# A change to a kernel

A Trainium2 kernel in raw Bass. Each change is traced through the code before it is run; then its result is given, and at the end why.

## The inputs

From the reference program:

~~~python
kernel_name = 'mk_cond_seq_d4_seqx_r4_57fb8c'
~~~

The reference program's inputs, by name, type and shape:

~~~text
x: float32 [2, 1024, 256]
cond_1024: float32 [2, 256]
L0_cond_Wm: float32 [256, 1536]
L0_cond_bm: float32 [1536]
L0_cond_Lam_re: float32 [64]
L0_cond_Lam_im: float32 [64]
L0_cond_B_re: float32 [64, 256]
L0_cond_B_im: float32 [64, 256]
L0_cond_C_re: float32 [256, 64]
L0_cond_C_im: float32 [256, 64]
L0_cond_D_diag: float32 [256]
L0_cond_log_step: float32 [64]
L0_cond_Wc: float32 [256, 512]
L0_cond_bc: float32 [512]
L0_cond_W1: float32 [256, 1024]
L0_cond_b1: float32 [1024]
L0_cond_W2: float32 [1024, 256]
L0_cond_b2: float32 [256]
L1_cond_norm1_w: float32 [256]
L1_cond_film1_w: float32 [256, 512]
L1_cond_film1_b: float32 [512]
L1_cond_q_w: float32 [256, 256]
L1_cond_q_b: float32 [256]
L1_cond_k_w: float32 [256, 256]
L1_cond_k_b: float32 [256]
L1_cond_v_w: float32 [256, 256]
L1_cond_v_b: float32 [256]
L1_cond_proj_w: float32 [256, 256]
L1_cond_proj_b: float32 [256]
L1_cond_norm2_w: float32 [256]
L1_cond_film2_w: float32 [256, 512]
L1_cond_film2_b: float32 [512]
L1_cond_mlp_w1: float32 [256, 1024]
L1_cond_mlp_b1: float32 [1024]
L1_cond_mlp_w2: float32 [1024, 256]
L1_cond_mlp_b2: float32 [256]
L2_cond_ln_g: float32 [256]
L2_cond_ln_b: float32 [256]
L2_cond_W1: float32 [256, 256]
L2_cond_b1: float32 [256]
L2_cond_W2: float32 [256, 8192]
L2_cond_b2: float32 [8192]
L3_cond_ln_g: float32 [256]
L3_cond_ln_b: float32 [256]
L3_cond_Wg: float32 [256, 256]
L3_cond_bg: float32 [256]
L3_cond_Wb: float32 [256, 256]
L3_cond_bb: float32 [256]
L3_cond_Wqkv: float32 [768, 256]
L3_cond_bqkv: float32 [768]
L3_cond_Wp: float32 [256, 256]
L3_cond_bp: float32 [256]
L3_cond_W1: float32 [1024, 256]
L3_cond_b1: float32 [1024]
L3_cond_W2: float32 [256, 1024]
L3_cond_b2: float32 [256]
~~~

## The kernel

This version passes the check below. Parts that the changes do not touch are left out, as marked.

~~~python
from contextlib import ExitStack
import numpy as np
import concourse.bass as bass
from concourse import mybir
F32 = mybir.dt.float32
BF16 = mybir.dt.bfloat16
F32R = mybir.dt.float32r
I32 = mybir.dt.int32
ALU = mybir.AluOpType
ACT = mybir.ActivationFunctionType
AX_X = mybir.AxisListType.X
P = 128
B, T, D = 2, 1024, 256
KB = D // P
NT = T // P
HALF = 512
NC = T // HALF
TPC = HALF // P
TWO = NT // 2
# ... lines 20 to 22 left out
HEADS, HD = 16, 16
GH = 4
NG = HEADS // GH
# ... lines 26 to 34 left out
JJ = GH // NROW
# ... lines 36 to 39 left out
UNIT = GH * TPC
NUNIT = B * NG * NC
NMAX = NUNIT * UNIT
NSTEP = NUNIT * NT
LEAD = UNIT + 10
# ... lines 45 to 47 left out
NEB = 3
# ... lines 49 to 64 left out
NTILE = NC * NF
LAG = 4
NLEAD = 5
def mlps(layer, turn, between, after):
    order, ups = [(turn, 0)], 0
    for d in range(B * NTILE):
        more = list(between.get(d, []))
        while ups < min(B * NTILE, d + 1 + LAG + max(0, 2 - d % NF if d else 0)):
            order += more[:1] + [(f"u{layer}", ups)]
            more = more[1:]
            if ups == NTILE - 1:
                order.append((turn, 1))
            ups += 1
        order += more + [(f"d{layer}", d)] + after.get(d, [])
    return order
def weave(*lists):
    return [x for n in range(max(map(len, lists))) for one in lists for x in one[n:n + 1]]
assert NLCH == 8 and TWO == P // GCOL
SCHED = [("nr", 0), ("nn", 0), ("gk", 0), ("ba", 0), ("n0", 0), ("sx", 1), ("bu", 0), ("gg", 0), ("sq", 1), ("cg", 0), ("as", 0), ("bu", 1), ("gr", 0), ("gg", 1),
         ("an", 0), ("nn", 1), ("ya", 0), ("n0", 1), ("ad", 0), ("gc", 0), ("cg", 1), ("y0", 0), ("yn", 0), ("ad", 1), ("bu", 2),
         ("ad", 2), ("ws", 0), ("bu", 3), ("yn", 1), ("gk", 1), ("lr", 0), ("bg", 0), ("ma", 0), ("ya", 1), ("lr", 1),
         ("y0", 1), ("mb", 0)]
FIRST = mlps(0, "m", {0: [None, ("ws", 1), ("yn", 2), ("yn", 3), None, ("lr", 2)], 4: [("lr", 3)], 6: [("gb", 0)],
                      8: [None, None, None, ("lr", 4)], 11: [("lr", 5)], 13: [("lr", 6)], 16: [None, None, None, ("lr", 7)]},
             {NTILE - 1: [("h0", 0)], B * NTILE - 6: [("wt", 0)], B * NTILE - 5: [("wh", 0)], B * NTILE - 4: [("wv", 0)],
              B * NTILE - 3: [("n1", 0)]})
SCHED += FIRST[1:] + [("h0", 1)]
SCHED += [("qk", 0), ("lb", 0), ("att", 0), ("az", 0), ("n1", 1), ("ao", 0), ("qk", 1), ("pr", 0), ("pn", 0),
          ("att", 1), ("ws", 2), ("az", 1)]
SECOND = mlps(1, "n2", {0: [None, ("pr", 1), ("pn", 1)]},
              {NTILE - 3: [("w3", 0)], NTILE: [("x2", 0)], NTILE + 1: [("a1", 0)], NTILE + 2: [("g", 0)], NTILE + 3: [("a2", 0)], NTILE + 4: [("f2", 0)],
               NTILE + 5: [("fn", 0)], NTILE + 7: [("n3", 0)], NTILE + 9: [("qk3", 0), ("qk3", 1)],
# ... lines 97 to 105 stand in the diff
SOLO = turn_step(NUNIT - 1) + 1
# ... lines 107 to 117 stand in the diff
AFTER[SOLO + TWO + 1] += [("hd", NUNIT - 2)]
AFTER[SOLO + TWO + 2] = [("hx", NUNIT - 2), ("p3a", TWO - 1)]
AFTER[SOLO + TWO + 3] = [("p3", TWO - 1), ("st", 1), ("ea", 1), ("eb", 1)]
AFTER[SOLO + TWO + 4] = [("p3a", TWO), ("p3", TWO)]
AFTER[SOLO + TWO + 5] = [("p3a", TWO + 1), ("p3", TWO + 1), ("st", NC), ("ea", NC)]
assert max(AFTER) < NSTEP - 1 and SOLO + TWO > NT * (NUNIT - 1)
for n in range(NSTEP):
    SCHED += [("step", n)] + AFTER.get(n, [])
SCHED += [("p3k", 2 * TWO - 1), ("hd", NUNIT - 1), ("hx", NUNIT - 1), ("eb", NC)]
SCHED += [(part, TWO + j) for j in range(TWO // NC, TWO) for part in ("p3a", "p3")]
SCHED += [("st", NC + 1), ("end", 1), ("ea", NC + 1), ("eb", NC + 1)]
def turned(b, stage):
    return [(b, stage, h, k) for h in range(NC) for k in range(KB)]
def attention(stage):
    if stage == "att":
        jobs = [("v", 0), ("s", 0), ("s", 1)] + [("v", j) for j in range(1, TWO)]
        for t in range(NT - 1):
            jobs += [("t", t)] + [("s", t + 2)] * (t + 2 < NT) + [("o", t - 2)] * (t >= 2)
            jobs += [(("hs", "hn")[t], 0)] if t < 2 else []
        return jobs
    return [("o", NT - 3), ("t", NT - 1)] if stage == "az" else [("o", NT - 2), ("o", NT - 1)]
def y0_tiles(stage):
    return range(TWO // NC) if stage == "ya" else range(TWO // NC, TWO)
def act_jobs(stage, b):
    if stage in ("n0", "m", "n1", "n2", "x2", "n3"):
        return turned(b, stage)
    if stage in ("ma", "mb"):
        return turned(b, "m")[:KB] if stage == "ma" else turned(b, "m")[KB:]
    if stage == "ad":
        return [(0, "ad", b)]
    if stage in ("gg", "ba", "gr", "gc", "gk", "lr"):
        return [(b, stage)]
# ... lines 150 to 163 left out
    if stage == "qk3":
# ... lines 165 to 167 left out
        return [(b, "qk3", side, c, k)]
    if stage == "v3":
        b, j = divmod(b, TWO)
        return [(b, "v3", j)]
    if stage in ("a1", "a2", "bt", "bm"):
        return [(b, stage)]
    if stage == "f2":
        return [(b, "f2", j) for j in range(TWO)]
# ... lines 176 to 178 left out
def dve_jobs(stage, b):
# ... lines 180 to 182 left out
    if stage == "p3a":
        return [(b // TWO, "p3", b % TWO)]
    if stage in ("hd", "hx"):
# ... lines 186 to 191 left out
def max_jobs(stage, n):
    if stage == "mx":
        return [("max", n)]
    if stage == "step":
        turn = [("turn", TURN[n])] if n in TURN else []
        return turn + [("max", LEAD + 2 * n + i) for i in range(2) if LEAD + 2 * n + i < NMAX]
    return [("turn", n)] if stage == "tm" else []
def number(jobs_of):
    jobs = [j for stage, b in SCHED for j in jobs_of(stage, b)]
    return {j: n for n, j in enumerate(jobs)}
def order(*stages):
    return {x: n for n, x in enumerate(x for x in SCHED if x[0] in stages)}
def evacuations(jobs):
    seen, out = [0, 0], []
    for _, tag, *_ in jobs:
        by_dve = int(tag in ("ad", "gc", "wt", "wv", "q", "k", "v1", "p", "o", "f2", "bt", "bm"))
# ... lines 208 to 210 left out
def build(nc, I, out):
    AJ, DJ, SJ, MJ = number(act_jobs), number(dve_jobs), number(split_jobs), number(max_jobs)
    AE = evacuations(AJ)
    NORM = order("n0", "y0", "h0", "pr", "f2", "end")
    BY_DVE = {x: n for n, x in enumerate(x for x in NORM if x != ("n0", 1))}
    PRE = order("y0", "h0", "pr", "f2")
    NORMED = order("h0", "pr", "f2")
    halves_done = [("nn", b, h) for tag, b in SCHED if tag == "nn" for h in range(NC)]
    halves_done += [("yn", *divmod(part, NC)) for tag, part in SCHED if tag == "yn"]
    FIRSTN_HALF = {x: n + 1 for n, x in enumerate(halves_done)}
    ctx = ExitStack()
    with ctx:
        def sb(name, shape, dt=F32):
            return ctx.enter_context(nc.sbuf_tensor(name, shape, dt))
        def sem(name):
            return ctx.enter_context(nc.semaphore(name))
        with ExitStack() as halves:
            def half(name, n):
                return halves.enter_context(nc.sbuf_tensor(name, [P, n], F32R))
# ... lines 230 to 233 left out
        with ExitStack() as rounded:
            def at(name, start, shape):
                n = int(np.prod(shape[1:]))
                with ExitStack() as room:
                    if start:
                        room.enter_context(nc.sbuf_tensor(f"BEFORE_{name}", [P, start], F32))
                    return room.enter_context(nc.sbuf_tensor(name, shape, F32R))
# ... lines 241 to 246 left out
            NMT = at("NMT", C20, [UNIT, NPART, P])
# ... lines 248 to 252 left out
            WQH = at("WQH", C20 + T // 2, [P, 3, KB, D])
# ... lines 254 to 259 left out
        R = sb("R", [P, 20736])
        X = sb("X", [P, B, NT, D])
# ... lines 262 to 301 left out
        NMX = sb("NMX", [P, 2, NC, UNIT])
        NMC = sb("NMC", [P, UNIT])
        RC = sb("RC", [P, UNIT])
# ... lines 305 to 342 left out
        XTR = XSR[:, :].rearrange("p (b k t) -> p b k t", b=B, k=KB)
# ... lines 344 to 352 left out
        PB = R[:, 12288:16384].rearrange("p (s j q) -> p s j q", s=2, j=GH)
        VP = [a.rearrange("p (t h c) -> p t h c", t=NT, h=HEADS)
              for a in (R[:, 8192:12288], W12[:, :, :].rearrange("p w n -> p (w n)"))]
        SUMS, HN = S2[:, 0:HALF], S2[:, HALF:2 * HALF]
        RS, RSR = (C2[:, NPART * P + 32 + i * UNIT:NPART * P + 32 + (i + 1) * UNIT] for i in range(2))
        X3 = [[XH0[:, :, :], XTR[:, 0]], [XH1[:, :, :], XTR[:, 1]]]
        W3 = [WQH, WQL]
# ... lines 360 to 364 left out
        PA = ctx.enter_context(nc.psum_tensor("PA", [P, 4, HALF], F32))
        PD = ctx.enter_context(nc.psum_tensor("PD", [P, 4, HALF], F32))
        PDF = PD[:, :, :].rearrange("p s q -> p (s q)").rearrange("p (s q) -> p s q", s=2)
        DR = nc.dram_tensor("qk_terms", [B, KB, 2, P, len(TERMS), T], F32, kind="Internal").ap()
        SUMD = nc.dram_tensor("row_sums", [GH, HALF], F32, kind="Internal").ap()
        RECD = nc.dram_tensor("row_reciprocals", [GH, HALF], F32, kind="Internal").ap()
# ... lines 371 to 419 left out
        s_afull = sem("act_bank_full")
# ... lines 421 to 423 left out
        s_dev = sem("dve_bank_evacuated")
# ... lines 425 to 456 left out
        s_mfull = sem("maxpass_full")
        s_mred = sem("maxpass_reduced")
        s_nmc = sem("negmax_joined")
        s_nmrow = [sem(f"negmax_rows{m % 4}") for m in range(4)]
        s_efull = sem("energy_full")
        s_exp3 = sem("probs3_ready")
# ... lines 463 to 476 left out
        def evacuated(e, *job):
            by_dve, n = AE[AJ[job]]
            e.wait_ge((s_aev, s_aevd)[by_dve], n)
# ... lines 480 to 483 left out
        def qk3_job(j):
            return act_jobs("qk3", j)[0]
        def store_parts(e, j):
            b, _, side, c, k = qk3_job(j)
# ... lines 488 to 495 left out
        def heads_out_stored(e, m):
            gg, c = divmod(m, NC)
            b, g = divmod(gg, NG)
            e.wait_ge(s_hin[b][c], 16 * GH * (g + 1))
        def run(engine_stages):
            for stage, b in SCHED:
# ... lines 502 to 505 left out
        def _(sp):
# ... lines 507 to 539 left out
            for n in range(NLCH + 2):
                if n < NLCH:
                    if n >= 2:
                        sp.wait_ge(s_afull, AJ[(n - 2, "lr")] + 1)
# ... lines 544 to 548 left out
                if n >= 2:
                    i = n - 2
                    evacuated(sp, i, "lr")
# ... lines 552 to 573 left out
            sp.wait_ge(s_afull, AJ[(1, "h0", NC - 1, NF - 1)] + 1)
# ... lines 575 to 581 left out
            def stack(upto):
                nonlocal loaded
                while loaded < upto:
                    gg = loaded
                    b, g = divmod(gg, NG)
                    k, r = g // (NG // KB), (g * GH * HD) % P
# ... lines 588 to 591 left out
                    for h in range(NROW):
                        for side in range(2):
                            rows = slice(h * HROW, h * HROW + KSTK)
                            sp.dma_start(STK[rows, slot(gg), side].bitcast(F32),
                                         DR[b, k, side, r:r + GH * HD].rearrange(
# ... lines 597 to 618 left out
            for m in range(NUNIT):
                gg, c = divmod(m, NC)
                sp.wait_ge(s_mred, MJ[("turn", m)] + 1)
# ... lines 622 to 638 left out
        def _(po):
# ... lines 640 to 718 left out
            def ada_rstd(_):
# ... lines 720 to 723 left out
            def gated_bias(_):
# ... lines 725 to 729 left out
            def last_norm_rows(_):
                po.wait_ge(s_ginl, 32)
                evacuated(po, 1, "gk")
# ... lines 733 to 751 left out
            def x2(b):
# ... lines 753 to 755 left out
            def v_padding(_):
                po.wait_ge(s_dfull, DJ[(1, "w21", NT - 1)] + 1)
                for a in range(B):
                    po.memset(VP[a][:, :, :, HD:2 * HD], 0.0).then_inc(s_vp, 1)
                    po.wait_ge(s_vp, 2 * a + 1)
                    po.memset(VP[a][:, :, :, HD:HD + 1], float(D) ** 0.5).then_inc(s_vp, 1)
            def qk3(j):
                high, low = parts(j)[:, 0], parts(j)[:, 1]
                evacuated(po, *qk3_job(j))
                po.tensor_tensor(low, low.bitcast(F32), high.bitcast(F32), ALU.subtract).then_inc(s_low3, 1)
            def heads_out(m):
# ... lines 767 to 772 left out
                po.dma_start(RS, SUMD.rearrange("j (a x) -> (j a) x", x=UNIT)).then_inc(s_sumin, 16)
                po.wait_ge(s_recip, m + 1)
                po.dma_start(RECD.rearrange("j (a x) -> (j a) x", x=UNIT), RSR).then_inc(s_recout, 16)
                po.wait_ge(s_recout, 16 * (m + 1))
                for j in range(GH):
# ... lines 778 to 780 left out
                po.wait_ge(s_recin, 16 * GH * (m + 1))
                po.tensor_tensor(HN, uo, SUMS, ALU.mult).then_inc(s_hn, 1)
                po.wait_ge(s_hn, m + 1)
                for j in range(GH):
                    k, r = divmod((g * GH + j) * HD, P)
                    po.dma_start(XT[r:r + HD, b, k, c * HALF:(c + 1) * HALF], HN[32 * j:32 * j + HD, :]
                                 ).then_inc(s_hin[b][c], 16)
            def step(n):
                m, kt = divmod(n, NT)
                if n == 0:
                    po.wait_ge(s_bp3, 1)
                    for b in range(B):
                        po.wait_ge(s_xn, (NORMED[("f2", b)] + 1) * NC)
                        for t in range(NT):
                            prebias(b, t, BC[:, BP3, :])
                if kt == 0 and 1 <= m < NUNIT - 1:
                    heads_out(m - 1)
            run({"nn": lambda b: None if b else first_rstd("n0", b), "sx": first_sums, "sq": first_squares, "bg": gated_bias, "as": ada_rstd, "gb": last_norm_rows, "bu": bu, "y0": lambda b: first_rstd("y0", b),
                 "d0": prebias_in_mlp(0, lambda b: BG[:, b, :]), "h0": normed("h0", 1e-6, rms=True), "att": att,
                 "pr": normed("pr", 1e-6, rms=True), "d1": prebias_in_mlp(1, lambda b: BC[:, MB2, :]), "x2": x2, "vp": v_padding,
                 "f2": normed("f2", 1e-5), "qk3": qk3, "step": step, "end": normed("end", 1e-5)})
        @block.scalar
        def _(act):
# ... lines 804 to 810 left out
            act.activation(COLB[:, :, :].rearrange("p n b -> p (n b)"), PD[:, 2, 0:NCB * B], ACT.Copy).then_inc(s_cbe, 1)
            seen = [0]
            def bank(*job):
                n = AJ[job]
                while AE[seen[0]][0]:
                    seen[0] += 1
                assert n == seen[0], (job, n, seen)
                seen[0] += 1
                act.wait_ge(s_afull, n + 1)
                return PA[:, n % 4, :]
            def full_bank(*job):
                n = AJ[job]
                act.wait_ge(s_afull, n + 1)
                return PA[:, n % 4, :]
# ... lines 825 to 833 left out
            def first_rows(_):
                n = GCOL * len(GROUPS[0])
                act.wait_ge(s_rowf, 1)
                act.activation(GR[0][0:n], PD[0:n, 0, :], ACT.Copy).then_inc(s_rowe, 1)
# ... lines 838 to 872 left out
            def high_weights(n):
                layer, w = divmod(n, 2)
                if layer == 0:
                    act.wait_ge(s_dfull, DJ[(w, "y0", TWO - 1)] + 1)
# ... lines 877 to 900 left out
            def last_weights(_):
                act.wait_ge(s_w3in, 32)
                act.wait_ge(s_sfull, B * NT)
                act.activation(WQH[:, :, :, :], WQ3[:, :, :, :], ACT.Copy).then_inc(s_w3high, 1)
            def last_tiles(b):
                for job in turned(b, "n3"):
                    _, _, h, k = job
                    o, q = bank(*job), P3 * KB + k
                    for dst in (X3[b][0], XT[:, b]):
# ... lines 910 to 912 left out
            def v3(j):
                b, j = divmod(j, TWO)
                if b == 0 and j == 0:
                    act.wait_ge(s_dfull, DJ[(1, "w21", NT - 1)] + 1)
                act.activation(VP[b][:, 2 * j:2 * j + 2, :, 0:HD],
                               bank(b, "v3", j).rearrange("p (t h d) -> p t h d", t=2, h=HEADS), ACT.Copy).then_inc(s_aev, 1)
# ... lines 919 to 936 left out
            def probs(b, t):
                act.wait_ge(s_nmax, b * NT + t + 1)
                act.activation(PX[:, t % 2, :], PDF[:, t % 2, :], ACT.Exp, bias=NMS[:, b, t:t + 1],
                               scale=float(D) ** -0.5, accum_out=SM[:, b, t:t + 1]).then_inc(s_exp1, 1)
            def probs_turned(b, t):
                for s in range(2):
                    act.activation(PTR[:, 0, t % NTURN, s * HALF:(s + 1) * HALF], full_bank(b, "p", t, s), ACT.Copy
                                   ).then_inc(s_ph, 1)
            def att(stage):
                def f(b):
                    for kind, t in attention(stage):
                        if kind == "s":
                            probs(b, t)
                        elif kind == "t":
                            probs_turned(b, t)
                return f
            def qk3(j):
                b, tag, side, c, k = qk3_job(j)
                if j >= NPARTS:
                    parts_stored(act, j - NPARTS)
                o = bank(b, tag, side, c, k)
                for dst in (parts(j)[:, 0], parts(j)[:, 1].bitcast(F32)):
                    i = act.activation(dst, o, ACT.Identity, bias=vec(("q3_b", "k3_b")[side], k))
                i.then_inc(s_aev, 1)
            def exp_table(_):
                act.activation(EONE[:, :], MHALF[:, 0:1], ACT.Exp)
            def rank_rows(tag, s):
                def f(b):
                    act.activation(Y8[:, s, :], bank(b, tag)[:, 0:QTOK], ACT.Copy).then_inc(s_aev, 1)
                return f
            def g(b):
# ... lines 968 to 973 stand in the diff
                    act.wait_ge(s_hn, m - 1)
# ... lines 975 to 990 stand in the diff
                 "gk": gate_rows("gk", 2), "gr": grouped_rows, "ba": state_maps, "lr": lr, "ad": hidden_rows, "n0": modulated("n0", PU),
                 "ma": modulated_tile("ma", PM, 0), "mb": modulated_tile("mb", PM, 0), "m": modulated_tile("m", PM, 0), "n1": modulated("n1", P1),
# ... lines 993 to 999 stand in the diff
            def row_columns(o, row):
                for k in range(KB):
                    m = pe.transpose(o[:, k * B:(k + 1) * B], row[:, k * P:(k + 1) * P], ident[0:B, 0:B])
                return m
            def cond_rows(o, g_):
                for k in range(KB):
                    for j, name in enumerate(GROUPS[g_]):
                        m = pe.matmul(o[GCOL * j:GCOL * (j + 1), :], CTX[:, k, :],
                                      WC[:, k, CW[name] * P:CW[name] * P + HALF], start=(k == 0), stop=(k == KB - 1))
                return m
            def cond_columns(o, g_):
                n = GCOL * len(GROUPS[g_])
                for i in range(HALF // P):
                    m = pe.transpose(o[:, i * n:(i + 1) * n], GR[g_][0:n, i * P:(i + 1) * P], ident[0:n, 0:n])
                return m
            def repeated_row(o, b, name, n):
                for k in range(KB):
                    m = pe.matmul(o, CTXB[:, b, k, :], WC[:, k, CW[name] * P:CW[name] * P + n], start=(k == 0), stop=(k == KB - 1))
                return m
            pe.wait_ge(s_const, 3)
            pe.wait_ge(s_rin, 16)
            for n in range(NCB):
                m = pe.transpose(PD[:, 2, n * B:(n + 1) * B], ROWS[:, n * P:(n + 1) * P], ident[0:B, 0:B])
            m.then_inc(s_cbf, 1)
            pe.wait_ge(s_tin, 16)
            pe.wait_ge(s_win[0], 32)
            cond_rows(PD[:, 0, :], 0).then_inc(s_rowf, 1)
            def first_columns(_):
                pe.wait_ge(s_rowe, 1)
                cond_columns(PD[:, 3, :], 0).then_inc(s_colf, 1)
            def d_banks_free():
                pe.wait_ge(s_cole, 1)
                pe.wait_ge(s_cbe, 1)
            def gates(b):
# ... lines 1034 to 1037 left out
                repeated_row(o[:, D:2 * D], b, "gate_ff", D).then_inc(s_afull, 1)
            def last_rows(b):
                if b == 0:
                    pe.wait_ge(s_ctxb, 1)
                repeated_row(abank(b, "gk"), b, "gamma", HALF).then_inc(s_afull, 1)
            def state_maps(b):
# ... lines 1044 to 1048 left out
                m.then_inc(s_afull, 1)
            def grouped_rows(b):
                pe.wait_ge(s_win[2], 16)
                cond_rows(abank(b, "gr"), 1).then_inc(s_afull, 1)
            def grouped_columns(b):
                evacuated(pe, b, "gr")
                cond_columns(abank(b, "gc"), 1).then_inc(s_afull, 1)
            def hidden_rows(i):
                if i == 0:
                    pe.wait_ge(s_ada, 1)
                    row_columns(abank(0, "ad", 0), TR[1]).then_inc(s_afull, 1)
                elif i == 1:
                    pe.wait_ge(s_l1in, 16)
                    evacuated(pe, 0, "ad", 0)
# ... lines 1063 to 1065 left out
                    m.then_inc(s_afull, 1)
                else:
                    pe.wait_ge(s_gelu, 1)
                    row_columns(abank(0, "ad", 2), TR[3]).then_inc(s_afull, 1)
            sa, sd = [0], [0]
            AORDER = list(AJ)
            hold = {"a": None, "d": d_banks_free}
            def bank(kind, jobs, seen, ps, ev, job, rows_):
                n = jobs[job]
                assert n == seen[0], (job, n, seen)
# ... lines 1076 to 1079 left out
                if n >= 4:
                    if kind == "a":
                        evacuated(pe, *AORDER[n - 4])
# ... lines 1083 to 1085 left out
            def abank(*job, rows_=P):
                return bank("a", AJ, sa, PA, None, job, rows_)
            def dbank(*job, rows_=P):
                return bank("d", DJ, sd, PD, s_dev, job, rows_)
            def turn(stage, src, norm=None):
                def f(b):
                    for job in act_jobs(stage, b):
                        h, k = job[2:]
                        if k == 0:
# ... lines 1095 to 1100 left out
                            elif stage == "x2":
                                pe.wait_ge(s_dev, DJ[(b, "w21", (h + 1) * TPC - 1)] + 1)
# ... lines 1103 to 1105 left out
                        m.then_inc(s_afull, 1)
# ... lines 1107 to 1112 left out
            def xt_ready(b, stage, h):
                evacuated(pe, b, stage, h, KB - 1)
            def lr(n):
                evacuated(pe, 0, "ad", 2)
# ... lines 1117 to 1122 left out
                m.then_inc(s_afull, 1)
            def bu(part):
                b, c = divmod(part, NC)
                if part == 0:
                    evacuated(pe, 0, "ba")
# ... lines 1128 to 1146 left out
            def up(stage, layer, src):
                parts = [a.rearrange("p (k n) -> p k n", k=KB) for a in (WH[layer][0], WL[0])]
                def f(part):
                    pe.wait_ge(s_wh, 2 * layer + 1)
                    for b, tag, c, f_ in act_jobs(stage, part):
# ... lines 1152 to 1157 left out
                        m.then_inc(s_afull, 1)
                return f
            def mlp_down(tag, hidden, layer):
                parts = [a.rearrange("p (f d) -> p f d", f=NF) for a in (WH[layer][1], WL[1])]
                def f(part):
# ... lines 1163 to 1165 left out
                    if f_ == 0:
# ... lines 1167 to 1170 left out
                        pe.wait_ge(s_dev, n)
                    pe.wait_ge(s_split, SJ[(b, hidden, c, f_)] + 1)
                    last = f_ == NF - 1
                    for t in range(TPC):
                        for w, x in TERMS:
                            m = pe.matmul(PD[:, (n + t) % 4, 0:D], HS[:, x, f_, t * P:(t + 1) * P], parts[w][:, f_, :],
# ... lines 1177 to 1179 left out
                    if last:
                        assert n == sd[0]
                        sd[0] += TPC
# ... lines 1183 to 1185 left out
            def wt(b):
# ... lines 1187 to 1191 left out
                m.then_inc(s_afull, 1)
# ... lines 1193 to 1195 left out
                m.then_inc(s_afull, 1)
            def wv(b):
                evacuated(pe, b, "wt", 1)
# ... lines 1199 to 1203 left out
                m.then_inc(s_afull, 1)
# ... lines 1205 to 1207 left out
                m.then_inc(s_afull, 1)
            def qk(b):
                pe.wait_ge(s_whalf, 2)
                terms = [(k, w, x) for k in range(KB) for w, x in TERMS]
                for name, weights in zip("qk", WQKV):
                    for c in range(NC):
                        pe.wait_ge(s_half1, (b * NC + c + 1) * KB)
                        for k in range(KB):
# ... lines 1216 to 1220 left out
                            m.then_inc(s_afull, 1)
            def scores(b, t):
                if t == 0:
                    evacuated(pe, b, "k", NC - 1, KB - 1)
# ... lines 1225 to 1232 left out
            def values(b, j):
                if b == 0 and j == 0:
                    evacuated(pe, 0, "wv", 0)
# ... lines 1236 to 1242 left out
                m.then_inc(s_afull, 1)
            def probs_turn(b, t):
                pe.wait_ge(s_exp1, b * NT + t + 1)
                for s in range(2):
# ... lines 1247 to 1250 left out
                    m.then_inc(s_afull, 1)
            def times_v1(b, t):
                evacuated(pe, b, "v1", TWO - 1)
                evacuated(pe, b, "p", t, 1)
                o = abank(b, "o", t)
                terms = [(kt, x, v) for kt in range(NT) for x, v in TERMS]
                for n, (kt, x, v) in enumerate(terms):
                    m = pe.matmul(o[:, 0:D], PTR[:, x, t % NTURN, kt * P:(kt + 1) * P], V[v][:, kt, :],
                                  start=(n == 0), stop=(n == len(terms) - 1))
                m.then_inc(s_afull, 1)
            def att(stage):
                def f(b):
                    if stage == "att" and b == 0:
                        pe.wait_ge(s_dev, sd[0])
# ... lines 1265 to 1270 left out
            def down(tag, src, s, ready):
                def f(b):
                    if tag == "a1":
# ... lines 1274 to 1280 left out
                    m.then_inc(s_afull, 1)
                return f
            def turned_ready(b):
                xt_ready(b, "x2", NC - 1)
            def gelu_ready(b):
                evacuated(pe, b, "g", P // GCOL - 1)
            def g(b):
                pe.wait_ge(s_lbrep, 16 * (P // GCOL - 1))
                evacuated(pe, b, "a1")
                banks = [abank(b, "g", j) for j in range(P // GCOL)]
                for k in range(KB):
                    for j, o in enumerate(banks):
# ... lines 1293 to 1295 left out
                        if k == KB - 1:
                            m.then_inc(s_afull, 1)
            def f2(b):
                evacuated(pe, b, "a2")
                banks = [abank(b, "f2", j) for j in range(TWO)]
                for u in range(2):
                    for j, o in enumerate(banks):
# ... lines 1303 to 1305 left out
                        if u == 1:
                            m.then_inc(s_afull, 1)
            def qk3(j):
# ... lines 1309 to 1315 left out
                for n, (i, w, x) in enumerate(terms):
                    m = pe.matmul(o, W3[w][:, side, i, k * P:(k + 1) * P], X3[b][x][:, i, c * HALF:(c + 1) * HALF],
                                  start=(n == 0), stop=(n == len(terms) - 1))
                m.then_inc(s_afull, 1)
            def v3(j):
                b, j = divmod(j, TWO)
                o = abank(b, "v3", j)
                terms = [(k, w, x) for k in range(KB) for w, x in TERMS]
                for u in range(2):
                    t = 2 * j + u
                    for n, (k, w, x) in enumerate(terms):
                        m = pe.matmul(o[:, u * D:(u + 1) * D], X3[b][x][:, k, t * P:(t + 1) * P], W3[w][:, 2, k, :],
                                      start=(n == 0), stop=(n == len(terms) - 1))
                m.then_inc(s_afull, 1)
            def bias_turned(b):
                o = abank(b, "bt")
                for k in range(KB):
                    m = pe.transpose(o[:, k * P:(k + 1) * P], BC[:, BV3, k * P:(k + 1) * P], ident[:, :])
                m.then_inc(s_afull, 1)
            def bias_projected(b):
                evacuated(pe, b, "bt")
                o = abank(b, "bm")
                for k in range(KB):
                    m = pe.matmul(o[:, 0:D], VB3[:, k, :], WP3[:, k, :], start=(k == 0), stop=(k == KB - 1))
                m.then_inc(s_afull, 1)
            def pair_bank(*job):
                n = MJ[job]
                if n >= 2:
                    pe.wait_ge(s_mred, n - 1)
                return n % 2 * 2
            def maxpass(n):
                m, r = divmod(n, UNIT)
                gg, c = divmod(m, NC)
                jj, r = divmod(r, UNIT // JJ)
                t, kc = divmod(r, NC)
                if n == 0:
                    pe.wait_ge(s_dev, sd[0])
                o = pair_bank("max", n)
                if n % (NC * UNIT) == 0:
                    pe.wait_ge(s_stack[gg], STACKED)
                q0 = c * HALF + t * P
                for h in range(NROW):
                    rows = slice(h * HROW, h * HROW + KSTK)
                    i = pe.matmul(PD[:, o + h, :], QS[rows, slot(gg), jj, q0:q0 + P],
                                  KS[rows, slot(gg), jj, kc * HALF:(kc + 1) * HALF], start=True, stop=True)
                i.then_inc(s_mfull, 1)
            def p3_ahead(part):
                b, j = divmod(part, TWO)
                n = DJ[(b, "p3", j)]
                heads_out_stored(pe, (B * NG - 2) * NC + j // (TWO // NC))
                pe.wait_ge(s_dev, n - 3)
                for u in range(2):
# ... lines 1368 to 1373 stand in the diff
                pe.transpose(PD[0:UNIT, o, 0:P], NMC[:, :], ident[:, :]).then_inc(s_mfull, 1)
            def energy(step, j):
                m, kt = divmod(step, NT)
                gg, c = divmod(m, NC)
                jj, h = divmod(j, NROW)
                e = step * GH + j
                if e >= NEB:
                    pe.wait_ge(s_exp3, e - NEB + 1)
                rows = slice(h * HROW, h * HROW + KFULL)
                pe.matmul(PA[:, e % NEB, :], KS[rows, slot(gg), jj, kt * P:(kt + 1) * P],
                          QS[rows, slot(gg), jj, c * HALF:(c + 1) * HALF], start=True, stop=True).then_inc(s_efull, 1)
            def times_v(step):
                m, kt = divmod(step, NT)
                gg, c = divmod(m, NC)
                b, g_ = divmod(gg, NG)
                pe.wait_ge(s_exp3, (step + 1) * GH)
# ... lines 1390 to 1402 stand in the diff
                energy(n, 3)
                more = [x for tag, x in max_jobs("step", n) if tag == "max"]
                for x in more[:1]:
                    maxpass(x)
                if n + 1 < NSTEP:
                    if kt == NT - 1:
                        nmrow_in(pe, m + 1)
                        if m + 1 == 2 * NC:
                            pe.wait_ge(s_onein[1], 16 * NROW)
                    energy(n + 1, 0)
                    energy(n + 1, 1)
                for x in more[1:]:
                    maxpass(x)
                if n == SOLO - 1:
                    hold["d"] = lambda: pe.wait_ge(s_mred, len(MJ))
                if n == NSTEP - 1:
                    p3_ahead(2 * TWO - 2)
                    times_v(n)
# ... lines 1421 to 1431 stand in the diff
                for t in range(TPC):
                    i = pe.transpose(o[:, t * P:(t + 1) * P], UOS[m % 2][:, t * P:(t + 1) * P], ident[:, :])
                i.then_inc(s_dfull, 1)
            def heads_back(m):
                pe.wait_ge(s_og, m - NUNIT + 3)
                o = dbank(m, "hx")
                for t in range(TPC):
                    i = pe.transpose(o[:, t * P:(t + 1) * P], OG[:, t, :], ident[:, :])
                i.then_inc(s_dfull, 1)
            held = []
            def p3_half(o, b, j, u):
                t = 2 * j + u
                ahead = b == B - 1 and j >= TWO // NC
                for k in range(int(ahead), KB):
                    m = pe.matmul(o[:, u * D:(u + 1) * D], XT[:, b, k, t * P:(t + 1) * P], WP3[:, k, :],
                                  start=(k == 0), stop=(k == KB - 1 and (u == 1 or not ahead)))
                return m
            def p3_first(part):
                b, j = divmod(part, TWO)
                c = j // (TWO // NC)
                if b:
                    heads_out_stored(pe, (B * NG - 2) * NC + c)
                    pe.wait_ge(s_dev, DJ[(NUNIT - NC + c, "hx")] + 1)
                else:
                    heads_out_stored(pe, (NG - 1) * NC + c)
                held.append(dbank(b, "p3", j))
                p3_half(held[-1], b, j, 0)
            def p3(part):
                b, j = divmod(part, TWO)
                p3_half(held[-1], b, j, 1).then_inc(s_dfull, 1)
            run({"n0": turn("n0", lambda b: XN[:, b], "n0"), "ad": hidden_rows, "lr": lr, "bu": bu, "ya": y0("ya"), "y0": y0("y0"),
                 "gg": gates, "gk": last_rows, "nn": lambda b: None if b else first_columns(b), "ba": state_maps, "gr": grouped_rows, "gc": grouped_columns,
                 "ma": turn("ma", lambda b: XN[:, b], "y0"), "mb": turn("mb", lambda b: XN[:, b], "y0"),
                 "m": turn("m", lambda b: XN[:, b], "y0"), "u0": up("u0", 0, "m"), "d0": mlp_down("w20", "h0", 0),
                 "n1": turn("n1", lambda b: XN[:, b], "h0"), "wt": wt, "wv": wv, "qk": qk, "att": att("att"), "az": att("az"), "ao": att("ao"),
                 "n2": turn("n2", lambda b: XN[:, b], "pr"), "u1": up("u1", 1, "n2"), "d1": mlp_down("w21", "h1", 1),
# ... lines 1468 to 1474 stand in the diff
            cnt = [0]
            def link(i):
                cnt[0] += 1
                i.then_inc(s_dstep, 1)
                ve.wait_ge(s_dstep, cnt[0])
            l0 = link
            ve.memset(SG[0:S5, 0:1], 2.0)
            ve.memset(SG[S5:2 * S5, 0:1], -2.0)
            ve.memset(SG[:, 1:2], -2.0)
            ve.memset(C2[:, 0:1], 1.0)
            l0(ve.memset(S2[:, 0:1], 0.0))
            ve.wait_ge(s_vin, 16)
            def tm(n):
                return TM[:, n:n + 1]
            ROUND = 1.5 * 2.0 ** 23
            DT, LR_, TH, RR, A0, A1, A2 = 0, 1, 2, 3, 10, 11, 12
            def exp(o, x):
                l0(ve.tensor_scalar(tm(A0), tm(x), -87.0, 88.0, ALU.max, ALU.min))
                l0(ve.tensor_scalar(tm(A1), tm(A0), 1.4426950408889634, ROUND, ALU.mult, ALU.add))
                l0(ve.tensor_scalar(tm(A1), tm(A1), -ROUND, None, ALU.add))
                l0(ve.scalar_tensor_tensor(tm(A0), tm(A1), -0.693359375, tm(A0), ALU.mult, ALU.add))
                l0(ve.scalar_tensor_tensor(tm(A0), tm(A1), 2.12194440e-4, tm(A0), ALU.mult, ALU.add))
                coef = [1 / 5040, 1 / 720, 1 / 120, 1 / 24, 1 / 6, 0.5, 1.0]
                l0(ve.tensor_scalar(tm(A2), tm(A0), coef[0], coef[1], ALU.mult, ALU.add))
                for q in coef[2:] + [1.0]:
                    l0(ve.tensor_scalar(tm(A2), tm(A2), tm(A0), q, ALU.mult, ALU.add))
                l0(ve.tensor_scalar(tm(A1), tm(A1), 127.0, 2.0 ** 23, ALU.add, ALU.mult))
                l0(ve.tensor_copy(TI[:, :], tm(A1)))
                l0(ve.tensor_tensor(tm(o), tm(A2), TI[:, :].bitcast(F32), ALU.mult))
            lam_re, lam_im = (VEC[:, VC[n]:VC[n] + 1] for n in ("lam_re", "lam_im"))
            l0(ve.tensor_copy(tm(LR_), VEC[:, VC["log_step"]:VC["log_step"] + 1]))
            exp(DT, LR_)
# ... lines 1507 to 1543 left out
            def cond_columns(o, g_):
                turned_ = o[:, 0:HALF // P * GCOL * len(GROUPS[g_])].rearrange("p (i j c) -> p j i c", i=HALF // P, c=GCOL)
                for j, name in enumerate(GROUPS[g_]):
# ... lines 1547 to 1591 left out
            link(cond_columns(PD[:, 3, :], 0))
# ... lines 1593 to 1597 left out
            def grouped_columns(b):
                cond_columns(bank_of(b, "gc"), 1).then_inc(s_aevd, 1)
                evacuated(ve, b, "gc")
# ... lines 1601 to 1614 left out
            def gated_maps(b):
                if b == 0:
                    ve.wait_ge(s_gin, 48)
                evacuated(ve, b, "gg")
# ... lines 1619 to 1627 left out
            def ada_stats(_):
# ... lines 1629 to 1631 left out
            def ada_normalise(_):
# ... lines 1633 to 1636 left out
            def hidden_rows(i):
                if i == 0:
                    ve.tensor_copy(ADC[:, :, :].rearrange("p k b -> p (k b)"), bank_of(0, "ad", 0)[:, 0:KB * B]).then_inc(s_aevd, 1)
                elif i == 1:
                    ve.tensor_tensor(TR[2], bank_of(0, "ad", 1)[0:B, 0:D], LNR[2], ALU.add).then_inc(s_aevd, 1)
                    evacuated(ve, 0, "ad", 1)
# ... lines 1643 to 1647 left out
            sd = [0]
            def bank(*job, rows_=P):
                n = DJ[job]
                assert n == sd[0], (job, n, sd)
                sd[0] += 1
                ve.wait_ge(s_dfull, n + 1)
                return PD[0:rows_, n % 4, :]
# ... lines 1655 to 1660 left out
            def add_bank(b, tag, j, pre=None):
# ... lines 1662 to 1664 left out
                ve.tensor_tensor(x, pair(bank(b, tag, j)), x, ALU.add).then_inc(s_dev, 1)
            def lb(_):
# ... lines 1667 to 1673 left out
            def bu(part):
# ... lines 1675 to 1679 left out
                ve.tensor_tensor(T1, bank(b, "bu", c, 0), C2[:, q], ALU.mult).then_inc(s_dev, 1)
                ve.tensor_tensor(T2, bank(b, "bu", c, 1), S2[:, q], ALU.mult).then_inc(s_dev, 1)
                ve.wait_ge(s_dev, sd[0])
# ... lines 1683 to 1687 left out
            def y0(stage):
                def f(b):
                    for j in y0_tiles(stage):
                        add_bank(b, "y0", j)
                    ve.wait_ge(s_dev, sd[0])
# ... lines 1693 to 1698 left out
            def split(stage):
                def f(part):
                    for job in split_jobs(stage, part):
# ... lines 1702 to 1705 left out
                        evacuated(ve, *job)
# ... lines 1707 to 1717 left out
            def d0(part):
                for b, _, t in dve_jobs("d0", part):
# ... lines 1720 to 1722 left out
                    ve.tensor_tensor(y, bank(b, "w20", t)[:, 0:D], GB[:, b, GF, :], ALU.mult).then_inc(s_dev, 1)
                    ve.wait_ge(s_dev, sd[0])
# ... lines 1725 to 1727 left out
            def d1(part):
                for b, _, t in dve_jobs("d1", part):
                    ve.wait_ge(s_pre, PRE[("pr", b)] * NC + t // TPC + 1)
                    x = X[:, b, t, :]
                    ve.tensor_tensor(x, bank(b, "w21", t)[:, 0:D], x, ALU.add).then_inc(s_dev, 1)
# ... lines 1733 to 1735 left out
            def other_stats(b, _):
                if b == 0:
                    stats(B - 1, lambda h: None, [NC - 1])
            def other_normalise(b, _):
                if b == 0:
                    normalise("h0", B - 1, False)
            def bank_of(*job):
                n = AJ[job]
                ve.wait_ge(s_afull, n + 1)
                return PA[:, n % 4, :]
# ... lines 1746 to 1749 left out
            def wv(b):
# ... lines 1751 to 1757 left out
                evacuated(ve, b, "wv", 1)
                ve.sem_inc(s_rowbias, 1)
            def weight_halves(_):
# ... lines 1761 to 1765 left out
            def tile_halves(b):
                for _, tag, h, k in turned(b, "n1"):
                    evacuated(ve, b, tag, h, k)
# ... lines 1769 to 1786 left out
            def values(b, j):
                o = pair(bank_of(b, "v1", j))
                ve.tensor_copy(V[0][:, two(j), :], o).then_inc(s_vhi, 1)
                ve.wait_ge(s_vhi, b * TWO + j + 1)
# ... lines 1791 to 1809 left out
            def pr(b):
                stats(b, lambda h: evacuated(ve, b, "o", (h + 1) * TPC - 1))
            def f2(b):
                for j in range(TWO):
                    n = AJ[(b, "f2", j)]
                    ve.wait_ge(s_afull, n + 1)
                    x = X[:, b, two(j), :]
                    ve.tensor_tensor(x, pair(PA[:, n % 4, :]), x, ALU.add).then_inc(s_aevd, 1)
                stats(b, lambda h: evacuated(ve, b, "f2", 2 * h + 1))
            def last_weights(_):
                ve.wait_ge(s_w3high, 1)
                ve.tensor_tensor(WQL[:, :, :, :], WQ3[:, :, :, :], WQH[:, :, :, :].bitcast(F32), ALU.subtract).then_inc(s_w3half, 1)
            def last_halves(b):
                for job in turned(b, "n3"):
                    _, _, h, k = job
                    high, low = (a[:, k, h * HALF:(h + 1) * HALF] for a in X3[b])
                    evacuated(ve, *job)
                    ve.tensor_tensor(low, XT[:, b, k, h * HALF:(h + 1) * HALF], high.bitcast(F32), ALU.subtract).then_inc(s_half3, 1)
            def bias_turned(b):
                ve.tensor_copy(VB3.rearrange("p k m -> p (k m)"), bank_of(b, "bt")[:, 0:KB * P]).then_inc(s_aevd, 1)
            def bias_projected(b):
                row = BC[:, BP3, :]
                ve.scalar_tensor_tensor(row, bank_of(b, "bm")[:, 0:D], float(D) ** -0.5, row, ALU.mult, ALU.add).then_inc(s_aevd, 1)
                evacuated(ve, b, "bm")
# ... lines 1834 to 1838 left out
            def reduce_max(n):
                m, r = divmod(n, UNIT)
                jj, r = divmod(r, UNIT // JJ)
# ... lines 1842 to 1844 left out
                ve.tensor_reduce(out, PD[:, o:o + NROW, :], axis=AX_X, op=ALU.max, negate=True).then_inc(s_mred, 1)
                if n % UNIT == UNIT - 1:
                    ve.wait_ge(s_mred, MJ[("max", n)] + 1)
                    ve.tensor_tensor(NMC[:, :], NMX[:, m % 2, 0, :], NMX[:, m % 2, 1, :], ALU.min).then_inc(s_nmc, 1)
            def turned_max(m):
                o = PD[0:UNIT, pair_bank("turn", m), 0:P]
# ... lines 1851 to 1853 left out
                ve.tensor_tensor(NMT[:, 1, :], o, NMT[:, 0, :], ALU.subtract).then_inc(s_mred, 1)
# ... lines 1855 to 1859 left out
            def step(n):
                m, kt = divmod(n, NT)
                for tag, x in max_jobs("step", n):
                    (turned_max if tag == "turn" else reduce_max)(x)
                if kt == 5 and 1 <= m < NUNIT - 1:
                    row_reciprocals(m - 1)
            def heads_turned(m):
                o = bank(m, "hd")
                link(ve.reciprocal(RC[:, :], o.rearrange("p (n c) -> p n c", c=32)[:, :, HD]))
                if m == NUNIT - 1:
                    ve.wait_ge(s_dfull, DJ[(m - 1, "hx")] + 1)
                ve.tensor_tensor(
                    OG[:, :, P - GH * HD:].rearrange("p t (h d) -> p t h d", h=GH),
                    o.rearrange("p (t h c) -> p t h c", t=TPC, h=GH)[:, :, :, 0:HD],
                    RC[:, :].rearrange("p (t h) -> p t h", t=TPC).unsqueeze(3).to_broadcast([P, TPC, GH, HD]),
                    ALU.mult).then_inc(s_og, 1)
                ve.wait_ge(s_og, m - NUNIT + 3)
                ve.sem_inc(s_dev, 1)
            def heads_back(m):
                c = m % NC
                rows = slice(P - GH * HD, P)
                ve.tensor_copy(XT[rows, B - 1, KB - 1, c * HALF:(c + 1) * HALF], bank(m, "hx")[rows, :]).then_inc(s_dev, 1)
            def p3(part):
                b, j = divmod(part, TWO)
                add_bank(b, "p3", j, ("f2", b))
            def last_stats(part):
                b, h = divmod(part, NC)
                ve.wait_ge(s_dev, DJ[(b, "p3", 2 * h + 1)] + 1)
# ... lines 1888 to 1907 left out
            run({"ws": low_weights, "pn": lambda b: normalise("pr", b, False),
# ... lines 1909 to 1912 left out
                 "f2": f2, "fn": lambda b: normalise("f2", b, True), "n3": last_halves, "w3": last_weights, "bt": bias_turned, "bm": bias_projected, "mx": reduce_max,
                 "tm": turned_max, "step": step, "hd": heads_turned, "hx": heads_back, "p3": p3, "st": last_stats, "ea": end_scaled, "eb": end_sum})
            assert sd[0] == len(DJ)
# ... lines 1916 to 1965 left out
~~~

## The check

Each version is built for the chip and then run in the instruction-level simulator with its race detector on. The run must end, and the outputs must be finite and agree with the reference within bounds. A version can fail by a data race, a semaphore race, a deadlock, NaN or inf, wrong values, a read of memory that it has not written, or a refusal by the build. The simulator fills memory that was never written with NaN and refuses most reads of bytes that still belong to an earlier tile.

## Change 1, to the kernel above

~~~diff
--- before.py
+++ after.py
@@ -97,9 +97,10 @@
                NTILE + 10: [("qk3", 2), ("qk3", 3)]})
 SCHED += SECOND[:1] + [("ws", 3), ("ao", 1)] + SECOND[1:]
 SCHED = [x for x in SCHED if x]
-SCHED += [("x2", 1), ("vp", 0), ("qk3", 4), ("a1", 1), ("bt", 0), ("g", 1), ("v3", 0), ("qk3", 5), ("a2", 1), ("bm", 0), ("f2", 1), ("fn", 1),
-          ("qk3", 6), ("qk3", 7), ("v3", 1), ("ex", 0), ("mx", 0), ("n3", 1), ("v3", 2), ("v3", 3), ("mx", 1)]
-EARLY = 2
+SCHED += [("x2", 1), ("vp", 0), ("qk3", 4), ("a1", 1), ("bt", 0), ("wm", 2), ("g", 1), ("wm", 2), ("qk3", 5), ("qk3", 6), ("a2", 1), ("bm", 0), ("mx", 0),
+          ("wm", 1), ("f2", 1), ("fn", 1), ("wm", 3), ("v3", 0), ("v3", 1), ("v3", 2), ("v3", 3), ("ex", 0), ("mx", 1), ("wn", 2), ("n3", 1),
+          ("qk3", 7), ("mx", 2)]
+EARLY = 3
 def turn_step(m):
     return NT * m + (UNIT - LEAD) // 2 + 1
 TURN = {turn_step(m): m for m in range(1, NUNIT)}
@@ -107,11 +108,11 @@
 for j in range(QJOBS):
     SCHED += [("qk3", QJOBS + j), ("mx", EARLY), ("mx", EARLY + 1)]
     EARLY += 2
-assert EARLY == UNIT + 2
+assert EARLY == UNIT + 3
 for j in range(TWO):
-    SCHED += [("v3", TWO + j), ("mx", EARLY), ("mx", EARLY + 1) if j else ("tm", 0)]
+    SCHED += [("e0", 0)] * (j == TWO - 1) + [("v3", TWO + j), ("mx", EARLY), ("mx", EARLY + 1) if j else ("tm", 0)]
     EARLY += 2 if j else 1
-SCHED += [("e0", 0)] + [("mx", n) for n in range(EARLY, LEAD)]
+assert EARLY == LEAD
 AFTER = {SOLO + 2 * j + i: [(("p3a", "p3")[i], j)] for j in range(TWO - 1) for i in range(2)}
 AFTER[SOLO + TWO - 1] += [("st", 0), ("end", 0), ("ea", 0)]
 AFTER[SOLO + TWO] += [("eb", 0)]
@@ -968,6 +969,11 @@
                 for j in range(P // GCOL):
                     act.activation(GT[:, :, j * QTOK:(j + 1) * QTOK], bank(b, "g", j).rearrange("p (k t) -> p k t", k=KB),
                                    ACT.Gelu).then_inc(s_aev, 1)
+            def first_probs(_):
+                act.wait_ge(s_afull, AJ[(1, "f2", TWO - 1)] + 1)
+                for e in range(NEB):
+                    act.wait_ge(s_efull, e + 1)
+                    act.activation(PB[:, 1, e, :], PA[:, e, :], ACT.Exp).then_inc(s_exp3, 1)
             def copy_heads_out(m):
                 act.wait_ge(s_pv, (m + 1) * NT)
                 if m >= 2:
@@ -975,16 +981,14 @@
                 act.activation(UOS[m % 2], PA[:, 3, :], ACT.Copy).then_inc(s_uo, 1)
             def step(n):
                 m, kt = divmod(n, NT)
-                if n == 0:
-                    act.wait_ge(s_afull, AJ[(1, "f2", TWO - 1)] + 1)
                 if n >= 2:
                     act.wait_ge(s_pv, n - 1)
-                for j in range(GH):
+                for j in range(0 if n else NEB, GH):
                     if j == 3 and kt == 0 and m >= 1:
                         copy_heads_out(m - 1)
                     e = n * GH + j
                     act.wait_ge(s_efull, e + 1)
-                    act.activation(PB[:, n % 2, j, :], PA[:, e % NEB, :], ACT.Exp).then_inc(s_exp3, 1)
+                    act.activation(PB[:, 1 - n % 2, j, :], PA[:, e % NEB, :], ACT.Exp).then_inc(s_exp3, 1)
                 if n == NSTEP - 1:
                     copy_heads_out(NUNIT - 1)
             run({"ws": high_weights, "nr": first_rows, "nn": first_normalise, "sx": first_sums, "yn": second_normalise, "gg": gate_rows("gg", 0),
@@ -993,7 +997,7 @@
                  "n2": modulated_tile("n2", P2, 1), "n3": last_tiles, "w3": last_weights, "v3": v3, "ex": exp_table,
                  "u0": hidden("u0", ACT.Gelu_apprx_tanh, "b1", 0), "u1": hidden("u1", ACT.Gelu, "mb1", 1),
                  "qk": qk, "att": att("att"), "az": att("az"), "x2": copied("x2", lambda b: X2T[b]), "a1": rank_rows("a1", 0), "a2": rank_rows("a2", 1),
-                 "g": g, "qk3": qk3, "step": step})
+                 "g": g, "qk3": qk3, "e0": first_probs, "step": step})
             assert all(by_dve for by_dve, _ in AE[seen[0]:])
         @block.tensor
         def _(pe):
@@ -1368,6 +1372,15 @@
                     t = 2 * j + u
                     pe.matmul(PD[:, n % 4, u * D:(u + 1) * D], XT[:, b, 0, t * P:(t + 1) * P], WP3[:, 0, :],
                               start=(u == 0), stop=False)
+            def spare(o, n):
+                for _ in range(n):
+                    pe.matmul(o, WQH[:, 0, 0, 0:P], X3[0][0][:, 0, 0:HALF], start=True, stop=True)
+            def spare_products(n):
+                pe.wait_ge(s_dev, sd[0])
+                spare(PD[:, 2, :], n)
+            def more_spare_products(n):
+                pe.wait_ge(s_mred, 1)
+                spare(PD[:, 0, :], n)
             def turn_max(m):
                 pe.wait_ge(s_nmc, m + 1)
                 o = pair_bank("turn", m)
@@ -1390,13 +1403,15 @@
                 if kt == 0 and m >= 1:
                     pe.wait_ge(s_uo, m)
                 for j in range(GH):
-                    i = pe.matmul(PA[32 * j:32 * j + 32, 3, :], VP[b][:, kt, g_ * GH + j, :], PB[:, step % 2, j, :],
+                    i = pe.matmul(PA[32 * j:32 * j + 32, 3, :], VP[b][:, kt, g_ * GH + j, :], PB[:, 1 - step % 2, j, :],
                                   start=(kt == 0), stop=(kt == NT - 1))
                 i.then_inc(s_pv, 1)
             def step(n):
                 m, kt = divmod(n, NT)
-                energy(n, 2)
                 if n >= 1:
+                    energy(n, 2)
+                    if n == 1:
+                        evacuated(pe, *AORDER[-1])
                     times_v(n - 1)
                 if n in TURN:
                     turn_max(TURN[n])
@@ -1421,11 +1436,11 @@
             def first_energies(_):
                 pe.wait_ge(s_onein[0], 16 * NROW * 2)
                 pe.wait_ge(s_vp, 2 * B)
-                for n in range(sa[0] - 4, sa[0]):
-                    evacuated(pe, *AORDER[n])
                 nmrow_in(pe, 0)
-                energy(0, 0)
-                energy(0, 1)
+                assert sa[0] % 4 == NEB and sa[0] == len(AJ) - 1
+                for j in range(NEB):
+                    evacuated(pe, *AORDER[sa[0] - NEB + j])
+                    energy(0, j)
             def heads_turned(m):
                 pe.wait_ge(s_uo, m + 1)
                 o = dbank(m, "hd")
@@ -1468,7 +1483,7 @@
                  "x2": turn("x2", lambda b: X[:, b]), "a1": down("a1", lambda b: X2T[b], 0, turned_ready), "g": g,
                  "a2": down("a2", lambda b: GT, 1, gelu_ready), "f2": f2,
                  "n3": turn("n3", lambda b: XN[:, b], "f2"), "qk3": qk3, "v3": v3, "bt": bias_turned, "bm": bias_projected, "mx": maxpass, "tm": turn_max,
-                 "e0": first_energies, "step": step, "hd": heads_turned, "hx": heads_back, "p3k": p3_ahead, "p3a": p3_first, "p3": p3})
+                 "e0": first_energies, "wm": spare_products, "wn": more_spare_products, "step": step, "hd": heads_turned, "hx": heads_back, "p3k": p3_ahead, "p3a": p3_first, "p3": p3})
             assert sa[0] == len(AJ) and sd[0] == len(DJ)
         @block.vector
         def _(ve):
~~~

### Trace

1. The diff, hunk by hunk.
 - SCHED tail: adds `("wm", …)` and `("wn", 2)`; moves `("mx", 0)`, `qk3` 6 and 7, `v3` 0 to 3, `ex` and `n3` 1; `EARLY` becomes 3.
 - Loops: `e0` goes before the last `v3`; the trailing `mx` list goes.
 - ACT: new `first_probs` writes `PB[:, 1, 0..2]` and increments `s_exp3`; `step` starts at j=3 for n=0; the `PB` slots are swapped.
 - PE: `spare` writes PD bank 2 or 0; `times_v` reads the swapped slot; `energy(0, 2)` moves into `e0`; bank 3 gets an evacuation wait in step 1.
 - `first_energies`: per-bank waits and three energies. The dispatch tables gain the new names.

2. Counts. UNIT=16, LEAD=26, TWO=4, NT=8. The old assert (2 to UNIT+2, two per trip) gives QJOBS=8. From 3, eight trips give 19 = UNIT+3. The v3 loop emits mx 19 and tm 0, then 20 and 21, 22 and 23, 24 and 25, so EARLY=26=LEAD. `step` starts maxima at LEAD+0. All 26 lead passes occur once, and passes 0..15 precede tm 0. `qk3` 4 to 7 and `v3` 0 to 3 each occur once. Both asserts hold.

3. `assert sa[0] % 4 == NEB and sa[0] == len(AJ) - 1`. Does len(AJ) divide by 4? The n0, m, n1, n2, x2 and n3 turns give 4 per b; qk 8 per b; v1, p and o multiples of 4; g and f2 four per b; qk3 16; v3 8. The rest: ad 3, gg 2, ba 1, gr 1, gc 1, gk 2, lr 8 (18); wt 2 and wv 2 (4); a1 2, a2 2, bt 1, bm 1 (6). The sum is 28. The up jobs are B·NC·NF = 4·NF per layer if one per part; that per-part count is left out. The remainder is then 0 and only `v3` 7 is left, on bank 3. The assert holds on the visible count.

4. e0 on PE. `evacuated(pe, *AORDER[sa[0] - NEB + j])` names v3 4, 5, 6, on banks 0, 1, 2, and `energy(0, j)` writes PA bank j. Each bank is drained first. Next v3 7 takes bank 3 after the job four back, qk3 15, is evacuated. Does anything overwrite bank 3 before ACT copies v3 7? Step 1 calls `evacuated(pe, *AORDER[-1])` before `times_v(0)`, bank 3's next writer. Closed.

5. `s_exp3` and `s_efull`. `first_probs` raises exp3 to 1, 2, 3 at efull 1, 2, 3. ACT then does v3 7, then step 0 with j=3 only: efull 4 gives exp3 4. PE step 0 skips `energy(0, 2)`, issued in e0, and issues `energy(0, 3)`: e=3 needs exp3 ≥ 1. Then e=4 needs 2 and e=5 needs 3. Step 1: e=6 needs 4, which ACT step 0 gives after e=3. `times_v(0)` needs 4. At the last step, 127, e=510 needs 508, all from steps 0 to 126. No energy is doubled or lost, and each wait has its increment ahead of it.

6. Does ACT blocked in e0 starve PE? The e0 energies need v3 4 to 6, already copied earlier on ACT, plus `nmrow_in(pe, 0)`, which follows tm 0 through DVE and SP, and the `s_vp` memsets on Pool. tm 0 comes in the first v3 trip. None of these needs v3 7. No cycle on the printed lines.

7. PB slots. Writer `1 - n % 2` and reader `1 - step % 2` agree, and `first_probs` uses slot 1 for step 0. Reuse: step n waits s_pv ≥ n-1, so step n-2's product is done. Slot 1 is R columns 14336 to 16383 and is now written before v3 7 finishes on PE. Could v3 7 read those bytes? It reads XH1, XTR[:,1], WQH and WQL. WQH is laid in the rounded region and XTR comes from XSR; the allocation lines of XH1 and WQL are left out. The old guard, f2's last `s_afull`, is retained for slot 1. Slot 0 is first written in step 1 after efull 5, and that matmul is issued after v3 7; the Trainium skill's TensorE page says matmuls complete in program order, so slot 0 is safe. No printed line puts a live tile under slot 1.

8. `spare` operands. `WQH[:, 0, 0, 0:P]` by `X3[0][0][:, 0, 0:HALF]` gives 128 by 512 fp32, one bank, the same dtypes and layout as the qk3 matmul. Are they written? Every wm follows qk3 0 to 4 on PE, which read the same weights and columns, so that queue has already waited for ACT's copies. Is XH0 overwritten before wn? `n3` 1 writes X3[1] and XT[:,1] only. Later qk3 7 and the b=1 projections still need WQH. No printed overwriter.

9. wm's bank. `pe.wait_ge(s_dev, sd[0])` covers all earlier PD evacuations that `s_dev` counts, the same wait that `maxpass(0)` uses. Two wm stages come after mx 0, which holds banks 0 and 1 (`n % 2 * 2` = 0, NROW banks; GH and JJ are consistent with NROW=2). wm writes bank 2, so DVE's reduction of banks 0 and 1 does not share a bank. mx 1 then overwrites bank 2 with start=True before any read.

10. wn writes bank 0 after `s_mred` ≥ 1, so reduce_max(0) has finished. DVE may meanwhile reduce banks 2 and 3. mx 2 rewrites bank 0 from the same queue, and reduce_max(2) waits for its `s_mfull`. No collision and no stale maximum. The `s_mred` count stays one per MJ job.

11. mx 0 now precedes qk3 7 and f2. Does `pe.wait_ge(s_stack[gg], STACKED)` for gg 0 need qk3 7? `stack` reads `DR[b, k, side, …]` with k = 0 for g = 0, so only k=0 jobs matter. The moved qk3 6 sits before mx 0; the index decoding of `qk3_job` and the SP interleaving of stores and stacks are left out. If j counts side, c, k, job 7 is k=1 and is not needed. If SP issued job 7's store ahead of stack 0, PE would hang here; no printed line says so.

12. DVE order round mx 0: bm, reduce_max(0), f2. On PE bm precedes mx 0, and f2's banks need bm and earlier jobs only. Pool runs qk3 6 before its f2, so low parts for mx 0 do not wait on f2's statistics. No loop visible.

13. `ex` now comes later but still before e0, after all Gelu work. The v3 0 copy into VP[0] comes later, and its dfull wait is kept. Closed.

14. Weighing. Bank ownership, semaphore counts, slot parity and asserts all close. The open places are SP's order before stack 0 and the bytes under PB slot 1, neither contradicted by a printed line. The riskiest new access is the early write of `PB[:, 1, e, :]`, closed as far as visible by the retained f2 wait and the slot swap. The forecast is a pass.

Verdict before the run: it passes the check (chance of passing: 77 in 100).

### Result

The version passed the check. It also gave the right result on a Trainium2 chip.

## Why change 1 passed

A near version failed with a data race:

~~~text
PsumBankConflict: PSUM bank conflict (core 0): DVE READ(PD) and the earlier PE WRITE(PD) both use PSUM bank 6, partitions 0-31, and nothing orders them: the earlier instruction is PE instruction #2622 and engine DVE is only synchronized with PE instructions through #2620.
Prior Instruction I-6127 :  PE Matmult out=[dt.float32@PD_set+1024:[[2048, 128], [1, 512]]] in=[dt.float32r@XH0_set:[[2048, 128], [1, 512]], dt.float32r@WQH_set:[[1536, 128], [1, 128]]] start_tensor_calc=True stop_tensor_calc=True tile_size=(128, 128) tile_position=(0, 0) 
[cut]
~~~

From that version to this one:

~~~diff
--- before.py
+++ after.py
@@ -99,5 +99,5 @@
 SCHED = [x for x in SCHED if x]
 SCHED += [("x2", 1), ("vp", 0), ("qk3", 4), ("a1", 1), ("bt", 0), ("wm", 2), ("g", 1), ("wm", 2), ("qk3", 5), ("qk3", 6), ("a2", 1), ("bm", 0), ("mx", 0),
-          ("wm", 1), ("f2", 1), ("fn", 1), ("wm", 3), ("v3", 0), ("v3", 1), ("v3", 2), ("v3", 3), ("ex", 0), ("mx", 1), ("wm", 2), ("n3", 1),
+          ("wm", 1), ("f2", 1), ("fn", 1), ("wm", 3), ("v3", 0), ("v3", 1), ("v3", 2), ("v3", 3), ("ex", 0), ("mx", 1), ("wn", 2), ("n3", 1),
           ("qk3", 7), ("mx", 2)]
 EARLY = 3
@@ -1373,8 +1373,13 @@
                     pe.matmul(PD[:, n % 4, u * D:(u + 1) * D], XT[:, b, 0, t * P:(t + 1) * P], WP3[:, 0, :],
                               start=(u == 0), stop=False)
+            def spare(o, n):
+                for _ in range(n):
+                    pe.matmul(o, WQH[:, 0, 0, 0:P], X3[0][0][:, 0, 0:HALF], start=True, stop=True)
             def spare_products(n):
                 pe.wait_ge(s_dev, sd[0])
-                for _ in range(n):
-                    pe.matmul(PD[:, 2, :], WQH[:, 0, 0, 0:P], X3[0][0][:, 0, 0:HALF], start=True, stop=True)
+                spare(PD[:, 2, :], n)
+            def more_spare_products(n):
+                pe.wait_ge(s_mred, 1)
+                spare(PD[:, 0, :], n)
             def turn_max(m):
                 pe.wait_ge(s_nmc, m + 1)
@@ -1479,5 +1484,5 @@
                  "a2": down("a2", lambda b: GT, 1, gelu_ready), "f2": f2,
                  "n3": turn("n3", lambda b: XN[:, b], "f2"), "qk3": qk3, "v3": v3, "bt": bias_turned, "bm": bias_projected, "mx": maxpass, "tm": turn_max,
-                 "e0": first_energies, "wm": spare_products, "step": step, "hd": heads_turned, "hx": heads_back, "p3k": p3_ahead, "p3a": p3_first, "p3": p3})
+                 "e0": first_energies, "wm": spare_products, "wn": more_spare_products, "step": step, "hd": heads_turned, "hx": heads_back, "p3k": p3_ahead, "p3a": p3_first, "p3": p3})
             assert sa[0] == len(AJ) and sd[0] == len(DJ)
         @block.vector
~~~

The change could most easily have broken at the spare products placed after `("mx", 1)`. With `return n % 2 * 2`, pass 0 owns PD slots 0 and 1 and pass 1 owns slots 2 and 3, and DVE reads the pair in `ve.tensor_reduce(out, PD[:, o:o + NROW, :], ...)`.

In the near version that place held `("wm", 2)`, which writes `PD[:, 2, :]`. Its only wait, `pe.wait_ge(s_dev, sd[0])`, counts ordinary PD evacuations and says nothing of `s_mred`. The message shows this write: `PD_set+1024` is slot 2 of 512 columns, the operands are `WQH` and `XH0`, and DVE is ordered only through PE #2620 while the write is #2622. The reader is likely `reduce_max(1)`; the message prints only a DVE read of PD.

Here `("wn", 2)` writes `PD[:, 0, :]` after `pe.wait_ge(s_mred, 1)`. The first reduction has then finished with slots 0 and 1, while the second may use 2 and 3. The next user of slot 0, `("mx", 2)`, is on the same queue with `start=True`, and its last matmul raises `s_mfull` for its reduction, whose wait is presumably the left-out line of `pair_bank`.

The rule, two engines on one bank and quadrant need an order, is in the message and the Trainium skill's PSUM page. This version also gave the right result on the chip.

The trace in hindsight. The forecast was right. Step 10 decided it: `wn` on slot 0 behind `s_mred` ≥ 1, with the DVE on slots 2 and 3; step 9 rightly keeps the earlier spares off slots 0 and 1.

Step 2's QJOBS=8 recounts: (19 − 3) / 2. Step 5's final numbers recount: e=510 needs 508.

Step 3 rested on a left-out per-part count of up jobs, step 7 on left-out allocations, and step 11 on left-out `qk3_job` decoding and SP order. The pass settles for the simulator that the builder's assert held, that no live tile was lost under `PB` slot 1, and that stack 0 did not hang PE.

To carry over. When filler matmuls are put between passes that alternate over PSUM bank pairs, check which pair the other engine may be reading at that exact place, and, if the filler writes into that pair, that its wait counts that reader's semaphore.
